# A change to a kernel

A Trainium2 kernel in raw Bass. Each change is traced through the code before it is run; then its result is given, and at the end why.

## The inputs

From the reference program:

~~~python
kernel_name = 'mk_seq_postln_d1_jaxref_r8_5f2a38'
_drawn_inputs = setup_inputs
def setup_inputs(seed: int=0):
    np.random.seed(seed)
    _w = jnp.asarray
    def _L0_attn_setup():
        import jax, jax.numpy as jnp
        import numpy as np
        import math
        B, L, D, H = (32, 64, 512, 32)
        HD = D // H
        key = jax.random.key(seed)
        ks = jax.random.split(key, 9)
        s = 1.0 / math.sqrt(D)
        return {'x': jax.random.normal(ks[0], (B, L, D), jnp.float32), 'Wq': jax.random.normal(ks[1], (D, D), jnp.float32) * s, 'bq': jax.random.normal(ks[2], (D,), jnp.float32) * s, 'Wk': jax.random.normal(ks[3], (D, D), jnp.float32) * s, 'bk': jax.random.normal(ks[4], (D,), jnp.float32) * s, 'Wv': jax.random.normal(ks[5], (D, D), jnp.float32) * s, 'bv': jax.random.normal(ks[6], (D,), jnp.float32) * s, 'Wo': jax.random.normal(ks[7], (D, D), jnp.float32) * s, 'bo': jax.random.normal(ks[8], (D,), jnp.float32) * s}
    _L0_attn_in = _L0_attn_setup()
    def _L0_ffn_setup():
        import jax, jax.numpy as jnp
        from jax import lax
        import numpy as np
        QMAX = 127.0
        key = jax.random.key(seed)
        k1, k2, k3, k4 = jax.random.split(key, 4)
        B, S, D_in, D_out = (4, 256, 512, 512)
        x = jax.random.normal(k1, (B, S, D_in), dtype=jnp.float32)
        weight_q = jax.random.randint(k2, (D_out, D_in), -127, 128, dtype=jnp.int32).astype(jnp.int8)
        weight_scale = (jax.random.uniform(k3, (D_out,), dtype=jnp.float32) + 0.5) * 0.01
        bias = jax.random.normal(k4, (D_out,), dtype=jnp.float32) * 0.02
        return {'x': x, 'weight_q': weight_q, 'weight_scale': weight_scale, 'bias': bias}
    _L0_ffn_in = _L0_ffn_setup()
    _d = {'L0_attn_x': _L0_attn_in['x'], 'L0_attn_Wq': _L0_attn_in['Wq'], 'L0_attn_bq': _L0_attn_in['bq'], 'L0_attn_Wk': _L0_attn_in['Wk'], 'L0_attn_bk': _L0_attn_in['bk'], 'L0_attn_Wv': _L0_attn_in['Wv'], 'L0_attn_bv': _L0_attn_in['bv'], 'L0_attn_Wo': _L0_attn_in['Wo'], 'L0_attn_bo': _L0_attn_in['bo'], 'L0_ffn_weight_q': _L0_ffn_in['weight_q'], 'L0_ffn_weight_scale': _L0_ffn_in['weight_scale'], 'L0_ffn_bias': _L0_ffn_in['bias']}
    _x0 = _d['L0_attn_x']
    _d['L0_attn_x'] = jax.random.normal(jax.random.fold_in(jax.random.key(seed), 1), (2, 512, 512), dtype=_x0.dtype)
    del _x0
    return _d
def setup_inputs(seed=0):
    import zlib
    import numpy as np
    out = dict(_drawn_inputs(seed))
    spreads = {}
    factors = {'L0_attn_bq': 6.112, 'L0_attn_bk': 64.0, 'L0_ffn_bias': 52.166}
    for name, (base, spread) in spreads.items():
        noise = np.random.default_rng([zlib.crc32(name.encode()), seed]).standard_normal(out[name].shape)
        drawn = base * np.exp(spread * noise) if base else spread * noise
        out[name] = jnp.asarray(drawn.astype(out[name].dtype))
    for name, factor in factors.items():
        out[name] = (out[name] * factor).astype(out[name].dtype)
    return out
~~~

## The kernel

This version passes the check below. Parts that the changes do not touch are left out, as marked.

~~~python
from contextlib import ExitStack
import concourse.bass as bass
from concourse import mybir
F32 = mybir.dt.float32
F32R = mybir.dt.float32r
BF16 = mybir.dt.bfloat16
I8 = mybir.dt.int8
I32 = mybir.dt.int32
ALU = mybir.AluOpType
ACT = mybir.ActivationFunctionType
AX = mybir.AxisListType
P = 128
B, L, D = 2, 512, 512
H, HD = 32, 16
KC = D // P
T = B * L
GH = 2
NG = H // GH
S4 = GH * B
GM = P // (GH * HD)
NB = 3
RB = NB * HD
RM = 3
HALF = P // GH
# ... lines 25 to 30 stand in the diff
BIG = -3.0e38
MAGIC = 1.5 * 2.0 ** 23
KB = 1024
Q_HI, Q_LO = slice(0, 2), 2
# ... lines 35 to 38 left out
S_BANKS = (0, 1), (4, 5), (2, 3), (6, 0), (3, 4)
T_BANKS = (2, 3), (0, 1), (4, 5), (1, 2), (5, 6)
# ... lines 41 to 47 stand in the diff
        def at(name, shape, dt, offset):
            return nc.alloc_sbuf_tensor_at(name, shape, dt, offset=base + offset)
        def sem(name):
            return ctx.enter_context(nc.semaphore(name))
        base = -(-nc.sbuf_base // 32) * 32
        ctx.enter_context(nc.sbuf_tensor("arena", [P, 220 * 256], F32))
        slots = at("slots", [P, KC, NB, 2, T], F32R, 0)
        v_all = at("v_all", [P, B * KC, D], F32, 96 * KB)
# ... lines 56 to 66 left out
        qkr = [at(f"qkr{r}", [P, 2, T], F32R, ring_at[r] * KB) for r in range(4)]
        qr, kr = [x[:, 0, :] for x in qkr], [x[:, 1, :] for x in qkr]
        probs = [at(f"probs{r}", [P, S4 * 1280], F32, (144 + 20 * r) * KB) for r in range(2)]
        sums = at("sums", [P, KC, T // 16], F32, 200 * KB)
        pv_sb = at("pv_sb", [P, 4, L], F32, 192 * KB)
# ... lines 72 to 102 stand in the diff
        negrows = [at(f"negrows{i}", [RM * S4 * KC, P], F32R, 201 * KB + 512 * i) for i in range(2)]
# ... lines 104 to 117 stand in the diff
        consts_loaded = sem("consts_loaded")
        hi_done, split_done = sem("hi_done"), sem("split_done")
        consts_done, bias_done = sem("consts_done"), sem("bias_done")
        proj_done, part_hi, parts_done, v_done = sem("proj_done"), sem("part_hi"), sem("parts_done"), sem("v_done")
        staged = [sem(f"staged{r}") for r in range(4)]
        rows_set = [sem(f"rows_set{r}") for r in range(4)]
        rings_ready, vring_ready, v_copied = sem("rings_ready"), sem("vring_ready"), sem("v_copied")
        s_ready, max_done, maxsplit = sem("s_ready"), sem("max_done"), sem("maxsplit")
        maxstep = sem("maxstep")
        mt_ready, mt_copied = sem("mt_ready"), sem("mt_copied")
        t_ready, exp_done, masked = sem("t_ready"), sem("exp_done"), sem("masked")
        pv_ready, pv_copied = sem("pv_ready"), sem("pv_copied")
        out_moved, sums_moved = [sem(f"out_moved{r}") for r in range(4)], sem("sums_moved")
        pool_step = sem("pool_step")
# ... lines 132 to 140 stand in the diff
            sem("rstd_done"), sem("x1_done"), sem("amax_done"), sem("xs_done"), sem("rs_done"))
        qa_done, ident_done, xqT_ready, xqT_done = (
            sem("qa_done"), sem("ident_done"), sem("xqT_ready"), sem("xqT_done"))
# ... lines 144 to 149 left out
        chunks = []
        for k in range(KC):
            chunks.append((WqT, k, 0, w_hi[0], w_lo[0]))
            chunks.append((xT, k, 0, x_hi[0], x_lo[0]))
        chunks += [(xT, k, L, x_hi[1], x_lo[1]) for k in range(KC)]
        chunks += [(WkT, k, 0, w_hi[1], w_lo[1]) for k in range(KC)]
# ... lines 156 to 161 stand in the diff
        def wait_all(eng, *waits):
            for x, v in waits:
                wait_pos(eng, x, v)
        def rounds(first, last, body):
            for M in range(first, last):
                for r in range(4):
# ... lines 168 to 268 stand in the diff
            for i in range(2):
                sp.wait_ge(stored[i], 16 * (T // P // 2))
        @block.tensor
        def _(pe):
# ... lines 273 to 296 left out
            def project_v(t):
# ... lines 298 to 302 left out
                    pe.wait_ge(v_done, t if t == 7 else t - 1)
                for k in range(KC):
# ... lines 305 to 311 stand in the diff
                    pe.wait_ge(max_done, 2 * (UNITS * k + u - 1))
                wait_pos(pe, exp_done, UNITS * (k - 2) + u - 1)
                if k >= 2 and u == 3:
                    pe.wait_ge(mt_copied, k)
# ... lines 316 to 322 left out
                mm.then_inc(s_ready, 1)
            def scores_t(n, r, u, last):
                k = n + 2
                if u == 0:
# ... lines 327 to 342 stand in the diff
                mm.then_inc(t_ready, 1)
            def values(n, r2, g):
# ... lines 345 to 383 left out
            step(1, 1, 0, t=False, v=False, between=V_BETWEEN[1])
            step(2, 2, 0, v=False)
            step(3, 3, 0)
# ... lines 387 to 400 stand in the diff
                pe.wait_ge(qa_done, t + 1)
                if t == 0:
# ... lines 403 to 405 left out
                for k in range(KC):
                    mm = nc.tensor.transpose(turned[:, k * P:(k + 1) * P], qa[t % 2][:, k * P:(k + 1) * P], ident_f[:, :])
                mm.then_inc(xqT_ready, 1)
            def int_layer(t):
# ... lines 410 to 412 left out
                for k in range(KC):
                    mm = nc.tensor.matmul(y2[t % 2], xqT[t % 2][:, k, :], wf[:, k, :],
# ... lines 415 to 443 stand in the diff
                src, k, _, to, _ = chunks[c]
                act.wait_ge(raw_loaded[c % 4], 16 * (c // 4 + 1))
                nc.scalar.activation(to[:, k, :], raw[c % 4][:, :], ACT.Copy).then_inc(hi_done, 1)
# ... lines 447 to 460 left out
            for c in range(EARLY, NC):
# ... lines 462 to 471 stand in the diff
                if t:
                    wait_pos(act, pv_ready, k - 3)
                    for u in range(m):
                        exps(k - 2, r % 2, u)
                if m:
                    act.wait_ge(mt_ready, k)
                    wait_pos(act, rows_set[(r + 1) % 4], 8 * (k - r) + (32 if r == 3 else 0))
                    nc.scalar.activation(negrows[(k - 1) % 2][:, :], mt_of(k - 1), ACT.Copy, scale=-1.0).then_inc(mt_copied, 1)
                if t:
# ... lines 481 to 512 stand in the diff
                                     accum_out=stat[:, 1, t:t + 1]).then_inc(sqs_done, 1)
                act.wait_ge(sqs_done, t + 1)
                nc.scalar.activation(stat[:, 2, t:t + 1], stat[:, 1, t:t + 1], ACT.Sqrt, bias=consts[:, 0:1],
                                     scale=1.0 / D).then_inc(std_done, 1)
            def quant(t):
                act.wait_ge(rs_done, t + 1)
                if t >= 2:
                    act.wait_ge(xqT_ready, t - 1)
                nc.scalar.activation(qa[t % 2][:, :], x1[t % 3][:, :], ACT.Identity, bias=consts[:, 1:2],
                                     scale=stat[:, 4, t:t + 1]).then_inc(qa_done, 1)
            def copy_T(t):
                act.wait_ge(xqT_ready, t + 1)
                if t >= 2:
                    act.wait_ge(y2_ready, t - 1)
                nc.scalar.activation(xqT[t % 2][:, :, :].rearrange("p k t -> p (k t)"), turned, ACT.Identity,
                                     bias=consts[:, 3:4]).then_inc(xqT_done, 1)
            def second(t):
                act.wait_ge(mean2_done, t + 1)
                nc.scalar.activation(sq[:, :], z2[t % 2][:, :], ACT.Square, bias=stat[:, 5, t:t + 1],
                                     accum_out=stat[:, 6, t:t + 1]).then_inc(sqs2_done, 1)
# ... lines 533 to 550 stand in the diff
            nc.vector.memset(consts[:, 1:2], MAGIC).then_inc(bias_done, 1)
            nc.vector.memset(consts[:, 3:4], -MAGIC).then_inc(bias_done, 1)
            def lo(c):
                _, k, _, h, to = chunks[c]
                dve.wait_ge(hi_done, c + 1)
                nc.vector.tensor_tensor(to[:, k, :], raw[c % 4][:, :], h[:, k, :].bitcast(F32),
                                        ALU.subtract).then_inc(split_done, 1)
# ... lines 558 to 576 left out
            def values(n):
                dve.wait_ge(proj_done, 16 + n + 1)
                nc.vector.tensor_tensor(v_all[:, n, :], banks[V_BANK[n]], bv_all[:, :],
                                        ALU.add).then_inc(v_done, 1)
            dve.wait_ge(consts_done, 3)
            def maxima(k, r, u):
                dve.wait_ge(s_ready, UNITS * k + u + 1)
                wait_pos(dve, max_done, 2 * (UNITS * k + u - 1))
                for hh in range(GH):
                    for i, b, width, col in unit(u):
                        to = masked_scores[:, (UNITS * k + u) % 2, 512 * hh + col:512 * hh + col + width]
                        op = nc.vector.tensor_tensor_reduce(
                            to, ring[:, s_banks(k, u)[hh], col:col + width], causal[:, L - width:L], 1.0, BIG,
# ... lines 590 to 608 stand in the diff
                wait_pos(dve, maxsplit, k - 1)
                for u in range(UNITS):
# ... lines 611 to 659 stand in the diff
                nc.vector.tensor_scalar(stat[:, 0, t:t + 1], stat[:, 0, t:t + 1], -1.0 / D, None,
                                        ALU.mult).then_inc(mean_done, 1)
            def over_std(t):
                dve.wait_ge(std_done, t + 1)
                nc.vector.reciprocal(stat[:, 2, t:t + 1], stat[:, 2, t:t + 1]).then_inc(rstd_done, 1)
            def normal(t):
# ... lines 666 to 671 left out
            def largest(t):
                dve.wait_ge(x1_done, t + 1)
                nc.vector.tensor_reduce(stat[:, 3, t:t + 1], x1[t % 3][:, :], AX.X, ALU.max,
                                        apply_absolute_value=True).then_inc(amax_done, 1)
            def step_size(t):
                dve.wait_ge(amax_done, t + 1)
                nc.vector.tensor_scalar(stat[:, 3, t:t + 1], stat[:, 3, t:t + 1], 1e-8, 1.0 / 127.0,
                                        ALU.max, ALU.mult).then_inc(xs_done, 1)
            def over_step(t):
                dve.wait_ge(xs_done, t + 1)
                nc.vector.reciprocal(stat[:, 4, t:t + 1], stat[:, 3, t:t + 1]).then_inc(rs_done, 1)
# ... lines 683 to 702 left out
            def minus_mean2(t):
                dve.wait_ge(z2_done, t + 1)
                nc.vector.tensor_scalar(stat[:, 5, t:t + 1], stat[:, 5, t:t + 1], -1.0 / D, None,
                                        ALU.mult).then_inc(mean2_done, 1)
            def over_std2(t):
                dve.wait_ge(std2_done, t + 1)
                nc.vector.reciprocal(stat[:, 7, t:t + 1], stat[:, 7, t:t + 1]).then_inc(rstd2_done, 1)
# ... lines 710 to 740 stand in the diff
            dve.wait_ge(stored[t % 2], 16 * (t // 2))
            nc.vector.tensor_scalar(res[t % 2][:, :], z2[t % 2][:, :], stat[:, 5, t:t + 1], stat[:, 7, t:t + 1],
                                    ALU.add, ALU.mult).then_inc(res_done, 1)
        @block.gpsimd
        def _(pool):
# ... lines 746 to 748 left out
            nc.gpsimd.affine_select(out=ident[:, :], in_=ident[:, :], compare_op=ALU.not_equal, fill=1.0, base=0,
# ... lines 750 to 755 stand in the diff
            nc.gpsimd.memset(kr[1][:, :].bitcast(F32), 1.0).then_inc(rings_ready, 1)
            nc.gpsimd.memset(kr[2][:, :].bitcast(F32), 1.0).then_inc(rings_ready, 1)
            nc.gpsimd.memset(v_ring[1][:, :, :], 1.0).then_inc(vring_ready, 1)
            def split_max(n, r2):
# ... lines 760 to 766 left out
                nc.gpsimd.tensor_copy(maxparts[r2][:, :, 1, :], rest).then_inc(maxstep, 1)
                pool.wait_ge(maxstep, 3 * n + 3)
                nc.gpsimd.tensor_tensor(maxparts[r2][:, :, 2, :], rest, maxparts[r2][:, :, 1, :],
# ... lines 770 to 777 stand in the diff
                v = probs[r2][:, off // w * w:off // w * w + S4 * w].rearrange("p (s w) -> p s w", w=w)
# ... lines 779 to 781 left out
            def step(k, r, M, m=True):
# ... lines 783 to 797 left out
            step(2, 2, 0)
            step(3, 3, 0)
# ... lines 800 to 819 stand in the diff
    from concourse.bass_utils import run_bass_kernel_spmd
# ... lines 821 to 844 left out
~~~

## The check

Each version is built for the chip and then run in the instruction-level simulator with its race detector on. The run must end, and the outputs must be finite and agree with the reference within bounds. A version can fail by a data race, a semaphore race, a deadlock, NaN or inf, wrong values, a read of memory that it has not written, or a refusal by the build. The simulator fills memory that was never written with NaN and refuses most reads of bytes that still belong to an earlier tile.

## Change 1, to the kernel above

~~~diff
--- before.py
+++ after.py
@@ -25,6 +25,7 @@
 UNITS = 5
 V_BETWEEN = {1: 0, 2: 1, 3: 2, 4: 3}, {0: 4, 1: 5, 2: 6, 3: 7}
 V_BANK = (6, 7, 6, 7, 6, 7, 6, 6)
+PARTED = NG // 2
 PV_GROUPS = (0,), (2,), (1, 3)
 PV_BETWEEN = {1: 0}
 PV_BEHIND = {3: 1, 4: 2}
@@ -41,7 +42,14 @@
 MT_BANK = 6
 FIRST_BANKS = (4, 5), (0, 1), (2, 3)
 MAX_FREES = (-1, 2, 4, 5, 7)
-EXP_FREES = (-1, -1, 0, 2, 3)
+LAST_BANKS = (0, 1), (2, 3)
+def pairs(n):
+    if n < PARTED:
+        return (n, 0), (n, 1)
+    first = PARTED + n % 4 // 2 * 4 + n % 2
+    return tuple((first + 2 * e, (n - PARTED) // 4) for e in range(2))
+GROUPS = (0, (0, 1), 3), (1, (0, 1), 7), (2, (0,), 9), (3, (0,), 11), (2, (1,), 13), (3, (1,), 15)
+PLACE = {(m, b): sum(len(GROUPS[i][1]) for i in range(g)) + bs.index(b) for g, (m, bs, _) in enumerate(GROUPS) for b in bs}
 def build(nc, xT, x, WqT, bq, WkT, bk, WvT, bv, WoT, bo, WfT, ws, fb, out):
     recips = nc.dram_tensor("recips", (KC, B, P // HD, L), F32, kind="Internal").ap()
     with ExitStack() as ctx:
@@ -72,31 +80,31 @@
         v_ring = [at(f"v_ring{r}", [P, B * KC, GH * 2 * HD], F32, (202 + 2 * r) * KB) for r in range(2)]
         late = at("late", [P, KC, 6, T], F32, 0)
         late_r = at("late_r", [P, KC, 6, T], F32R, 0)
-        wo_raw = [at(f"wo_raw{k}", [P, D], F32, (24 * (k // 2) + 8 + 2 * (k % 2)) * KB) for k in range(KC)]
-        wo_lo = at("wo_lo", [P, KC, D], F32R, 184 * KB)
-        wo_hi = at("wo_hi", [P, KC, D], F32R, 128 * KB)
-        wf = at("wf", [P, KC, D], BF16, 212 * KB)
-        wf_words = at("wf_words", [P, KC, D // 4], I32, 216 * KB)
-        bo_all = at("bo_all", [P, D], F32, 218 * KB)
+        wo_lo = at("wo_lo", [P, KC, D], F32R, 120 * KB)
+        wo_hi = at("wo_hi", [P, KC, D], F32R, 212 * KB)
+        wf = at("wf", [P, KC, D], BF16, 8 * KB)
+        wf_words = at("wf_words", [P, KC, D // 4], I32, 32 * KB)
+        bo_row = at("bo_row", [1, D], F32, 34 * KB)
         xb = at("xb", [P, T // P, D], F32, 96 * KB)
-        z = [at(f"z{i}", [P, D], F32, (144, 146, 182)[i] * KB) for i in range(3)]
-        x1 = [at(f"x1{i}", [P, D], F32, (148 + 2 * i) * KB) for i in range(3)]
-        x1b = [at(f"x1b{i}", [P, D], F32, (120 + 2 * i) * KB) for i in range(3)]
-        qa = [at(f"qa{i}", [P, D], F32, (154 + 2 * i) * KB) for i in range(2)]
-        xqT = [at(f"xqT{i}", [P, KC, P], BF16, (160 + i) * KB) for i in range(2)]
-        y = [at(f"y{i}", [P, D], F32, (162 + 2 * i) * KB) for i in range(2)]
-        z2 = [at(f"z2{i}", [P, D], F32, (166 + 2 * i) * KB) for i in range(2)]
-        res = [at(f"res{i}", [P, D], F32, (170 + 2 * i) * KB) for i in range(2)]
-        sq = at("sq", [P, D], F32, 174 * KB)
-        fb_all = at("fb_all", [P, D], F32, 176 * KB)
-        ws_all = at("ws_all", [P, D], F32, 178 * KB)
-        stat = at("stat", [P, 8, T // P], F32, 180 * KB)
+        z = [at(f"z{i}", [P, D], F32, (184 + 2 * i) * KB) for i in range(3)]
+        sq = at("sq", [P, D], F32, 190 * KB)
+        x1 = [at(f"x1{i}", [P, D], F32, (128 + 2 * i) * KB) for i in range(3)]
+        stat = at("stat", [P, 8, T // P], F32, 134 * KB)
+        qa = [at(f"qa{i}", [P, D], F32, (206 + 2 * i) * KB) for i in range(2)]
+        xqT = [at(f"xqT{i}", [P, KC, P], BF16, (210 + i) * KB) for i in range(2)]
+        y = [at(f"y{i}", [P, D], F32, (56 + 2 * i) * KB) for i in range(2)]
+        z2 = [at(f"z2{i}", [P, D], F32, (80 + 2 * i) * KB) for i in range(2)]
+        x1b = [at(f"x1b{i}", [P, D], F32, 2 * i * KB) for i in range(3)]
+        res = [at(f"res{i}", [P, D], F32, (6, 24)[i] * KB) for i in range(2)]
+        fb_all = at("fb_all", [P, D], F32, 26 * KB)
+        ws_all = at("ws_all", [P, D], F32, 28 * KB)
         causal = at("causal", [P, 512], F32, 206 * KB)
         masked_scores = at("masked_scores", [P, 2, 1024], BF16, 208 * KB)
         def sb(name, shape, dt):
             return ctx.enter_context(nc.sbuf_tensor(name, shape, dt))
         ident = sb("ident", [P, P], BF16)
         ident_f = sb("ident_f", [P, P], F32)
+        ones = sb("ones", [1, P], F32)
         rowmax = [sb(f"rowmax{i}", [P, S4, KC], F32) for i in range(2)]
         maxrest = sb("maxrest", [P, S4 * KC], F32)
         maxparts = [sb(f"maxparts{i}", [P, GH, RM, B * KC], BF16) for i in range(2)]
@@ -104,14 +112,16 @@
         consts = sb("consts", [P, 4], F32)
         ring = ctx.enter_context(nc.psum_tensor("ring", [P, 7, 512], F32))
         pv = ctx.enter_context(nc.psum_tensor("pv", [P, 512], F32))
-        rows = [ring[:, 0, :], ring[:, 1, :], pv[:, :], ring[:, 2, :], ring[:, 3, :]]
-        turned = ring[:, 4, :]
-        y2 = [ring[:, 5, :], ring[:, 6, :]]
+        rows = [ring[:, 4, :], ring[:, 5, :], ring[:, 6, :], ring[:, 0, :], pv[:, :], ring[:, 4, :], ring[:, 5, :], ring[:, 6, :]]
+        turned = ring[:, 1, :]
+        y2 = [ring[:, 2, :], ring[:, 3, :]]
         banks = [ring[:, i, :] for i in range(7)] + [pv[:, :]]
         def mt_of(n):
             return (pv[:, :] if n == 0 else ring[:, MT_BANK, :]).bitcast(BF16)[0:RM * S4 * KC, 0:P]
         def probs_at(j, hh, b):
             return 512 * hh + (1024 * b, 2048 + 1024 * b, 4096 + 256 * b, 2048 + 1024 * b + 384)[j]
+        def t_banks(n, u):
+            return T_BANKS[u] if n < NG - 2 else LAST_BANKS[(UNITS * n + u) % 2]
         def s_banks(k, u):
             return FIRST_BANKS[(UNITS * k + u) % 3] if k < 2 else S_BANKS[u]
         raw_loaded = [sem(f"raw_loaded{i}") for i in range(4)]
@@ -132,9 +142,9 @@
         recips_out, recips_in = sem("recips_out"), [[sem(f"recips_in{m}_{b}") for b in range(B)] for m in range(KC)]
         recip_done, attn_f_done, attn_hi_done, attn_done = (
             sem("recip_done"), sem("attn_f_done"), sem("attn_hi_done"), sem("attn_done"))
-        wo_loaded, late_loaded = sem("wo_loaded"), sem("late_loaded")
-        xb_loaded, scale_loaded = sem("xb_loaded"), sem("scale_loaded")
-        wo_hi_done, wo_done, wf_done, xb_done = sem("wo_hi_done"), sem("wo_done"), sem("wf_done"), sem("xb_done")
+        late_loaded, bo_loaded = sem("late_loaded"), sem("bo_loaded")
+        xb_loaded, scale_loaded = [sem(f"xb_loaded{b}") for b in range(B)], sem("scale_loaded")
+        ones_ready, wf_done = sem("ones_ready"), sem("wf_done")
         y1_ready, z_done, mean_done, sqs_done, std_done = (
             sem("y1_ready"), sem("z_done"), sem("mean_done"), sem("sqs_done"), sem("std_done"))
         rstd_done, x1_done, amax_done, xs_done, rs_done = (
@@ -156,6 +166,9 @@
         chunks += [(WvT, k, 0, w_hi[0], w_lo[0]) for k in range(KC)]
         NC = len(chunks)
         EARLY = NC - KC
+        chunks += [(WoT, k, 0, wo_hi, wo_lo) for k in range(KC)]
+        TAIL = ((0, 2, None), (1, 3, None), (2, None, None), (3, None, 0), (None, 4, 1), (None, 5, 2), (4, 6, 3), (5, 7, None),
+                (6, None, None), (7, None, 4), (None, None, 5), (None, None, 6), (None, None, 7))
         def wait_pos(eng, s, v):
             if v > 0:
                 eng.wait_ge(s, v)
@@ -168,101 +181,128 @@
                     body(4 * M + r, r, M)
         @block.sync
         def _(sp):
-            for c, (src, k, col, _, _) in enumerate(chunks):
+            def load(c):
+                src, k, col, _, _ = chunks[c]
                 if c >= 4:
                     sp.wait_ge(split_done, c - 3)
                 sp.dma_start(raw[c % 4][:, :], src[k * P:(k + 1) * P, col:col + 512]).then_inc(raw_loaded[c % 4], 16)
+            for c in range(len(chunks)):
+                load(c)
                 if c == 5:
                     sp.dma_start(bias_q[:, :], bq).then_inc(consts_loaded, 16)
                     sp.dma_start(bias_k[:, :], bk).then_inc(consts_loaded, 16)
                     sp.dma_start(bv_all[:, :], bv.partition_broadcast(P)).then_inc(consts_loaded, 16)
-            def stage(n, r, m):
+            def stage(n, r):
                 wait_pos(sp, t_ready, UNITS * (n - 3))
                 for hh in range(GH):
-                    mine, to = slice(r + 4 * hh, P, P // HD), HALF * hh
-                    sp.dma_start(qkr[r][to:to + RB, :, :].bitcast(F32),
-                                 slots[mine, m, :, :, :].bitcast(F32)).then_inc(staged[r], 16)
+                    to = HALF * hh
+                    if n < PARTED:
+                        sp.dma_start(qkr[r][to:to + RB, :, :].bitcast(F32),
+                                     slots[r + 4 * hh:P:P // HD, n // 4, :, :, :].bitcast(F32)).then_inc(staged[r], 16)
+                    else:
+                        for e, (pair, b) in enumerate(pairs(n)):
+                            sp.dma_start(qkr[r][to:to + RB, :, e * L:(e + 1) * L].bitcast(F32),
+                                         slots[pair % 4 + 4 * hh:P:P // HD, pair // 4, :, :, b * L:(b + 1) * L].bitcast(F32)
+                                         ).then_inc(staged[r], 16)
             def set_rows(n, r):
                 sp.wait_ge(mt_copied, n + 1)
                 for hh in range(GH):
                     of = slice(hh * RM * B * KC, (hh + 1) * RM * B * KC)
                     sp.dma_start(qr[r][HALF * hh + RB:HALF * hh + RB + RM, :].bitcast(F32),
                                  negrows[n % 2][of, :].bitcast(F32)).then_inc(rows_set[r], 16)
-            def move_out(n, r, m):
+            def move_out(n, r):
                 sp.wait_ge(pv_copied, n + 1)
-                for b in range(B):
-                    p = 2 * GH * HD * b + HD
-                    sp.dma_start(late[32 * r:32 * r + 32, m, 0, b * L:(b + 1) * L],
+                for e, (pair, b) in enumerate(pairs(n)):
+                    p, f = 2 * GH * HD * e + HD, 32 * (pair % 4)
+                    sp.dma_start(late[f:f + 32, pair // 4, 0, b * L:(b + 1) * L],
                                  pv_sb[p:p + GH * HD, r, :]).then_inc(out_moved[r], 16)
-            def move_sums(m):
+            def move_sums(g):
+                m, bs, n = GROUPS[g]
+                sp.wait_ge(pv_copied, n + 1)
                 for hh, p in ((0, 0), (1, 3 * HD)):
-                    sp.dma_start(sums[64 * hh:64 * hh + 64, m, :], pv_sb[p:P:64, :, :]).then_inc(sums_moved, 16)
-            def send(m0, m1):
-                sp.wait_ge(recip_done, m1)
-                for m in range(m0, m1):
-                    for hh in range(GH):
+                    if n < PARTED:
+                        sp.dma_start(sums[64 * hh:64 * hh + 64, m, :], pv_sb[p:P:64, :, :]).then_inc(sums_moved, 16)
+                    else:
+                        to, of = 64 * bs[0] + 32 * hh, n % 4 - 1
+                        sp.dma_start(sums[to:to + 32, m, :], pv_sb[p:P:64, of:of + 2, :]).then_inc(sums_moved, 16)
+            def send(g):
+                m, bs, n = GROUPS[g]
+                sp.wait_ge(recip_done, g + 1)
+                for hh in range(GH):
+                    if n < PARTED:
                         sp.dma_start(recips[m].rearrange("b (r hh) q -> hh (b r) q", hh=GH)[hh],
                                      sums[64 * hh:64 * hh + 64, m, :]).then_inc(recips_out, 16)
-            def spread(m0, m1):
-                sp.wait_ge(recips_out, 32 * m1)
-                for m in range(m0, m1):
-                    for b in range(B):
-                        sp.dma_start(late[:, m, 1, b * L:(b + 1) * L],
-                                     recips[m, b].unsqueeze(1).broadcast_to([P // HD, HD, L])).then_inc(recips_in[m][b], 16)
+                    else:
+                        of = 64 * bs[0] + 32 * hh
+                        sp.dma_start(recips[m, bs[0]].rearrange("(x hh) q -> hh x q", hh=GH)[hh],
+                                     sums[of:of + 32, m, :]).then_inc(recips_out, 16)
+            def spread(g):
+                m, bs, _ = GROUPS[g]
+                sp.wait_ge(recips_out, 32 * (g + 1))
+                for b in bs:
+                    sp.dma_start(late[:, m, 1, b * L:(b + 1) * L],
+                                 recips[m, b].unsqueeze(1).broadcast_to([P // HD, HD, L])).then_inc(recips_in[m][b], 16)
+            def load_x(b):
+                sp.dma_start(xb[:, b * KC:(b + 1) * KC, :],
+                             x[b * L:(b + 1) * L, :].rearrange("(t p) n -> p t n", p=P)).then_inc(xb_loaded[b], 16)
             for s in (*out_moved, sums_moved):
                 sp.sem_inc(s, 16)
             sp.wait_ge(parts_done, 13)
             sp.wait_ge(rings_ready, 1)
-            stage(0, 0, 0)
+            stage(0, 0)
             sp.wait_ge(rings_ready, 2)
-            stage(1, 1, 0)
+            stage(1, 1)
             sp.wait_ge(rings_ready, 3)
-            stage(2, 2, 0)
+            stage(2, 2)
             set_rows(0, 0)
             sp.wait_ge(rings_ready, 4)
-            stage(3, 3, 0)
+            stage(3, 3)
             set_rows(1, 1)
-            stage(4, 0, 1)
+            stage(4, 0)
             set_rows(2, 2)
             def step(k, r, M):
-                stage(k + 1, (r + 1) % 4, M + (1 if r == 3 else 0))
-                move_out(k - 4, r, M - 1)
-                if r == 3:
-                    move_sums(M - 1)
+                if k + 1 < NG:
+                    stage(k + 1, (r + 1) % 4)
+                move_out(k - 4, r)
+                if k in (7, 11, 13, 15):
+                    move_sums((7, 11, 13, 15).index(k))
                 set_rows(k - 1, (r + 3) % 4)
-                if 8 <= k < 8 + KC:
+                if k == 8:
                     sp.wait_ge(staged[3], 32 * 2)
-                    sp.dma_start(wo_raw[k - 8][:, :], WoT[(k - 8) * P:(k - 7) * P, :]).then_inc(wo_loaded, 16)
-            rounds(1, NG // 4 - 1, step)
-            for r in range(4):
-                k = NG - 4 + r
-                if r < 3:
-                    stage(k + 1, r + 1, KC - 1)
-                move_out(k - 4, r, KC - 2)
-                if r == 3:
-                    move_sums(KC - 2)
-                set_rows(k - 1, (r + 3) % 4)
-                if r == 1:
-                    send(0, 2)
-                if r == 2:
-                    spread(0, 2)
-            move_out(NG - 4, 0, KC - 1)
-            send(2, 3)
+                    sp.dma_start(wf_words[:, :, :], WfT.rearrange("(k p) n -> p k n", p=P)).then_inc(late_loaded, 16)
+                    sp.dma_start(bo_row[:, :], bo.unsqueeze(0)).then_inc(bo_loaded, 16)
+                if k == 9:
+                    send(0)
+                if k == 10:
+                    spread(0)
+                if k == 12:
+                    send(1)
+                if k == 14:
+                    spread(1)
+                    sp.wait_ge(v_copied, PARTED + 4)
+                    load_x(0)
+                if k == 15:
+                    send(2)
+            rounds(1, NG // 4, step)
+            spread(2)
+            move_out(NG - 4, 0)
+            send(3)
             set_rows(NG - 1, 3)
-            spread(2, 3)
-            sp.dma_start(wf_words[:, :, :], WfT.rearrange("(k p) n -> p k n", p=P)).then_inc(late_loaded, 16)
-            sp.dma_start(bo_all[:, :], bo.partition_broadcast(P)).then_inc(late_loaded, 16)
-            move_out(NG - 3, 1, KC - 1)
-            sp.wait_ge(v_copied, NG)
-            sp.dma_start(xb[:, :, :], x.rearrange("(t p) n -> p t n", p=P)).then_inc(xb_loaded, 16)
-            move_out(NG - 2, 2, KC - 1)
-            sp.wait_ge(pv_copied, NG)
-            move_sums(KC - 1)
-            move_out(NG - 1, 3, KC - 1)
-            send(KC - 1, KC)
-            spread(KC - 1, KC)
+            spread(3)
+            sp.wait_ge(attn_f_done, 4)
             sp.dma_start(fb_all[:, :], fb.partition_broadcast(P)).then_inc(scale_loaded, 16)
             sp.dma_start(ws_all[:, :], ws.partition_broadcast(P)).then_inc(scale_loaded, 16)
+            move_sums(4)
+            move_out(NG - 3, 1)
+            send(4)
+            sp.wait_ge(v_copied, NG)
+            load_x(1)
+            spread(4)
+            move_out(NG - 2, 2)
+            move_sums(5)
+            move_out(NG - 1, 3)
+            send(5)
+            spread(5)
             for t in range(T // P):
                 sp.wait_ge(res_done, t + 1)
                 sp.dma_start(out[t * P:(t + 1) * P, :], res[t % 2][:, :]).then_inc(stored[t % 2], 16)
@@ -305,7 +345,7 @@
                     project(4 + t // 4, k, t % 4, banks[V_BANK[t]])
             def scores(k, r, u):
                 if u == 0:
-                    pe.wait_ge(staged[r], 8 * (k - r) + 32)
+                    pe.wait_ge(staged[r], 32 * (k // 4 + 1) if k < PARTED else 64 * (k // 4))
                 if k < 2:
                     wait_pos(pe, max_done, 2 * (UNITS * k + u - 2))
                 else:
@@ -327,16 +367,14 @@
                     pe.wait_ge(rows_set[r], 8 * (n - r) + 32)
                 if last:
                     pe.wait_ge(max_done, 2 * UNITS * NG)
-                    pe.wait_ge(exp_done, UNITS * n + EXP_FREES[u])
+                    pe.wait_ge(exp_done, UNITS * n + u - 1)
                 else:
                     pe.wait_ge(max_done, 2 * UNITS * k + MAX_FREES[u])
-                if last and u == 4:
-                    pe.wait_ge(mt_copied, NG)
                 for i, b, width, col in unit(u):
                     j = 3 - i
                     for hh in range(GH):
                         rows_of = slice(HALF * hh, HALF * hh + RB + RM)
-                        mm = nc.tensor.matmul(ring[:, T_BANKS[u][hh], col:col + width],
+                        mm = nc.tensor.matmul(ring[:, t_banks(n, u)[hh], col:col + width],
                                               kr[r][rows_of, b * L + j * P:b * L + (j + 1) * P],
                                               qr[r][rows_of, b * L + j * P:(b + 1) * L], start=True, stop=True,
                                               skip_group_check=True)
@@ -387,14 +425,15 @@
             rounds(1, NG // 4, step)
             step(NG, 0, 0, s=False)
             step(NG + 1, 1, 0, s=False, m=None)
-            for g in range(len(PV_GROUPS)):
-                values(NG - 1, 1, g)
             def out_proj(t, m0, m1):
+                c = slice(t * P, (t + 1) * P)
+                if m0 == 0:
+                    nc.tensor.matmul(rows[t], ones[:, :], bo_row[:, :], start=True, stop=False)
                 for m in range(m0, m1):
-                    c = slice(t * P, (t + 1) * P)
+                    pe.wait_ge(attn_done, PLACE[m, t // KC] + 1)
                     for n, (a, w) in enumerate(((0, wo_hi), (1, wo_hi), (0, wo_lo))):
-                        mm = nc.tensor.matmul(rows[t % 5], late_r[:, m, 3 + a, c], w[:, m, :],
-                                              start=(m == 0 and n == 0), stop=(m == KC - 1 and n == 2))
+                        mm = nc.tensor.matmul(rows[t], late_r[:, m, 3 + a, c], w[:, m, :],
+                                              start=False, stop=(m == KC - 1 and n == 2))
                 if m1 == KC:
                     mm.then_inc(y1_ready, 1)
             def transposes(t):
@@ -415,29 +454,36 @@
                                           start=(k == 0), stop=(k == KC - 1))
                 mm.then_inc(y2_ready, 1)
             NT = T // P
+            pe.wait_ge(mt_copied, NG)
+            pe.wait_ge(bo_loaded, 16)
+            pe.wait_ge(ones_ready, 1)
+            pe.wait_ge(split_done, len(chunks))
+            for t in range(2):
+                out_proj(t, 0, KC - 1)
+            for t in range(2):
+                out_proj(t, KC - 1, KC)
+            for g in range(len(PV_GROUPS)):
+                values(NG - 1, 1, g)
             pe.wait_ge(exp_done, UNITS * NG)
-            pe.wait_ge(mt_copied, NG)
-            pe.wait_ge(wo_done, KC)
-            for m in range(KC - 1):
-                pe.wait_ge(attn_done, B * (m + 1))
-                for t in (0, 1, 3, 4, 2):
-                    if m == 0 and t == 2:
-                        pe.wait_ge(pv_copied, NG)
-                    out_proj(t, m, m + 1)
-            pe.wait_ge(attn_done, B * (KC - 1) + 1)
-            for t in range(4):
-                out_proj(t, KC - 1, KC)
-            pe.wait_ge(attn_done, B * KC)
-            out_proj(4, KC - 1, KC)
-            pe.wait_ge(wf_done, 1)
+            for t in range(2, 4):
+                out_proj(t, 0, KC)
+            pe.wait_ge(wf_done, KC)
             for t in range(NT):
                 transposes(t)
-                if t + 5 < NT:
-                    pe.wait_ge(z_done, t + 1)
-                    out_proj(t + 5, 0, 1)
+                if t == 0:
+                    pe.wait_ge(pv_copied, NG)
+                if t < 4:
+                    if t > 0:
+                        pe.wait_ge(z_done, t)
+                    out_proj(4 + t, 0, 2)
+                if t in (2, 3):
+                    for late_t in (2 * t, 2 * t + 1):
+                        if late_t < 4 + t or t == 3:
+                            out_proj(late_t, 2, 3)
                 int_layer(t)
-                if t + 5 < NT:
-                    out_proj(t + 5, 1, KC)
+                if t == 3:
+                    for late_t in range(4, NT):
+                        out_proj(late_t, KC - 1, KC)
         @block.scalar
         def _(act):
             def hi(c):
@@ -462,10 +508,14 @@
                 hi(c)
             evacuate(2)
             evacuate(3)
+            for c in range(NC, len(chunks)):
+                hi(c)
             def exps(n, r2, u):
                 act.wait_ge(t_ready, UNITS * n + u + 1)
+                if n == 1 and u == 3:
+                    act.wait_ge(split_done, len(chunks))
                 o = probs[r2][:, 1024 * u:1024 * (u + 1)].rearrange("p (h w) -> p h w", h=GH)
-                first, second = T_BANKS[u]
+                first, second = t_banks(n, u)
                 nc.scalar.activation(o, ring[:, first:second + 1, :], ACT.Exp,
                                      scale=HD ** -0.5).then_inc(exp_done, 1)
             def step(k, r, M, t=True, v=True, m=2):
@@ -481,32 +531,38 @@
                     for u in range(m, UNITS):
                         exps(k - 2, r % 2, u)
                 if v:
-                    q = (r + 1) % 4
-                    act.wait_ge(pv_ready, k - 2)
-                    act.wait_ge(out_moved[q], 8 * (k - 3 - q) + 16)
-                    act.wait_ge(sums_moved, 8 * (k - 3 - q) + 16)
-                    nc.scalar.copy(pv_sb[:, q, :], pv[:, :]).then_inc(pv_copied, 1)
+                    copy_pv(k - 3)
+                if 10 <= k < 10 + KC:
+                    whole_weights(k - 10)
+            def copy_pv(n):
+                q = n % 4
+                act.wait_ge(pv_ready, n + 1)
+                act.wait_ge(out_moved[q], 32 * (n // 4) + 16)
+                act.wait_ge(sums_moved, 32 * (n // 4 + (n >= NG - 2)) + 16)
+                nc.scalar.copy(pv_sb[:, q, :], pv[:, :]).then_inc(pv_copied, 1)
+            def whole_weights(k):
+                act.wait_ge(late_loaded, 16)
+                nc.scalar.copy(wf[:, k, :], wf_words[:, k, :].bitcast(I8)).then_inc(wf_done, 1)
             step(1, 1, 0, t=False, v=False)
             step(2, 2, 0, v=False)
             step(3, 3, 0)
             rounds(1, NG // 4, step)
             def attn_hi(m, b):
                 c = slice(b * L, (b + 1) * L)
-                act.wait_ge(attn_f_done, B * m + b + 1)
+                act.wait_ge(attn_f_done, PLACE[m, b] + 1)
                 nc.scalar.activation(late_r[:, m, 3, c], late[:, m, 5, c], ACT.Copy).then_inc(attn_hi_done, 1)
-            step(NG, 0, 0, m=2)
+            step(NG, 0, 0)
             for m in range(2):
                 for b in range(B):
                     attn_hi(m, b)
-            step(NG + 1, 1, 0, v=False, m=0)
-            for b in range(B):
-                attn_hi(2, b)
-            act.wait_ge(late_loaded, 32)
-            nc.scalar.copy(wf[:, :, :].rearrange("p k n -> p (k n)"),
-                           wf_words[:, :, :].rearrange("p k n -> p (k n)").bitcast(I8)).then_inc(wf_done, 1)
+            attn_hi(2, 0)
+            for u in range(3):
+                exps(NG - 1, 1, u)
+            attn_hi(3, 0)
+            for u in range(3, UNITS):
+                exps(NG - 1, 1, u)
+            copy_pv(NG - 2)
             nc.scalar.activation(consts[:, 2:3], consts[:, 0:1], ACT.Sqrt).then_inc(wf_done, 1)
-            for b in range(B):
-                attn_hi(KC - 1, b)
             def first(t):
                 act.wait_ge(mean_done, t + 1)
                 nc.scalar.activation(sq[:, :], z[t % 3][:, :], ACT.Square, bias=stat[:, 0, t:t + 1],
@@ -533,18 +589,24 @@
                 act.wait_ge(sqs2_done, t + 1)
                 nc.scalar.activation(stat[:, 7, t:t + 1], stat[:, 6, t:t + 1], ACT.Sqrt, bias=consts[:, 0:1],
                                      scale=1.0 / D).then_inc(std2_done, 1)
-            NT = T // P
             first(0)
             first(1)
-            for i in range(NT + 3):
-                if 0 <= i - 3:
-                    second(i - 3)
-                if i < NT:
-                    quant(i)
-                if i + 2 < NT:
-                    first(i + 2)
-                if 0 <= i - 1 < NT:
-                    copy_T(i - 1)
+            copy_pv(NG - 1)
+            for here, ahead, done in TAIL:
+                if here is None and ahead == 4:
+                    attn_hi(3, 1)
+                if done is not None:
+                    second(done)
+                if here is not None:
+                    quant(here)
+                if ahead is not None:
+                    first(ahead)
+                if here is not None and here % 4 > 0:
+                    copy_T(here - 1)
+                if here == 1:
+                    attn_hi(2, 1)
+                if ahead == 4 or done == 4:
+                    copy_T(done + 2 if ahead == 4 else 7)
         @block.vector
         def _(dve):
             nc.vector.memset(consts[:, 0:1], 1e-5).then_inc(consts_done, 1)
@@ -590,19 +652,22 @@
                             ALU.add, ALU.max, rowmax[r % 2][:, B * hh + b, i:i + 1])
                     op.then_inc(max_done, 1)
             nc.vector.tensor_copy(ident_f[:, :], ident[:, :]).then_inc(ident_done, 1)
-            def reciprocals(m0, m1):
-                dve.wait_ge(sums_moved, 32 * m1 + 16)
-                nc.vector.reciprocal(sums[:, m0:m1, :], sums[:, m0:m1, :]).then_inc(recip_done, m1 - m0)
+            def reciprocals(g):
+                m, bs, n = GROUPS[g]
+                of = slice(0, P) if n < PARTED else slice(64 * bs[0], 64 * bs[0] + 64)
+                dve.wait_ge(sums_moved, 32 * (g + 1) + 16)
+                nc.vector.reciprocal(sums[of, m, :], sums[of, m, :]).then_inc(recip_done, 1)
             def scaled(m, b):
                 c = slice(b * L, (b + 1) * L)
-                for r in range(4):
-                    dve.wait_ge(out_moved[r], 32 * (m + 1) + 16)
+                steps = [4 * m + r for r in range(4)] if m < 2 else [PARTED + 4 * b + 2 * (m - 2) + r for r in range(2)]
+                for n in steps:
+                    dve.wait_ge(out_moved[n % 4], 32 * (n // 4 + 1) + 16)
                 dve.wait_ge(recips_in[m][b], 16)
                 nc.vector.tensor_tensor(late[:, m, 5, c], late[:, m, 0, c], late[:, m, 1, c],
                                         ALU.mult).then_inc(attn_f_done, 1)
             def attn_lo(m, b):
                 c = slice(b * L, (b + 1) * L)
-                dve.wait_ge(attn_hi_done, B * m + b + 1)
+                dve.wait_ge(attn_hi_done, PLACE[m, b] + 1)
                 nc.vector.tensor_tensor(late_r[:, m, 4, c], late[:, m, 5, c], late_r[:, m, 3, c].bitcast(F32),
                                         ALU.subtract).then_inc(attn_done, 1)
             def step(k, r, M, between={}):
@@ -611,49 +676,30 @@
                     if u in between:
                         values(between[u])
                     maxima(k, r, u)
-            for k in range(4):
-                step(k, k, 0, V_BETWEEN[k] if k < 2 else {})
-            rounds(1, NG // 4 - 1, step)
-            for r in range(4):
-                step(NG - 4 + r, r, KC - 1)
-                if r == 0:
-                    reciprocals(0, 2)
-            reciprocals(2, 3)
-            for m in range(2):
-                for b in range(B):
-                    scaled(m, b)
-            dve.wait_ge(wo_loaded, 16 * KC)
-            dve.wait_ge(t_ready, UNITS * (NG - 2))
-            for k in range(KC):
-                nc.vector.tensor_copy(wo_hi[:, k, :], wo_raw[k][:, :]).then_inc(wo_hi_done, 1)
-            for k in range(KC):
-                dve.wait_ge(wo_hi_done, k + 1)
-                nc.vector.tensor_tensor(wo_lo[:, k, :], wo_raw[k][:, :], wo_hi[:, k, :].bitcast(F32),
-                                        ALU.subtract).then_inc(wo_done, 1)
-            for m in range(2):
-                for b in range(B):
-                    attn_lo(m, b)
-            for b in range(B):
-                scaled(2, b)
-            for n in (NG - 2, NG - 1):
-                dve.wait_ge(pv_ready, n + 1)
-                dve.wait_ge(out_moved[n % 4], 32 * (KC - 1) + 16)
-                dve.wait_ge(sums_moved, 32 * (KC - 1) + 16)
-                nc.vector.tensor_copy(pv_sb[:, n % 4, :], pv[:, :]).then_inc(pv_copied, 1)
-            for b in range(B):
-                attn_lo(2, b)
-            reciprocals(KC - 1, KC)
-            for b in range(B):
-                scaled(KC - 1, b)
-            for b in range(B):
-                attn_lo(KC - 1, b)
+            for k in range(2):
+                step(k, k, 0, V_BETWEEN[k])
+            for c in range(NC, len(chunks)):
+                lo(c)
+            for k in range(2, NG):
+                step(k, k % 4, k // 4)
+                if k in (8, 12, 14):
+                    reciprocals((8, 12, 14).index(k))
+            reciprocals(3)
+            early = [(0, 0), (0, 1), (1, 0), (1, 1), (2, 0)]
+            for m, b in early:
+                scaled(m, b)
+            for m, b in early:
+                attn_lo(m, b)
+            scaled(3, 0)
+            attn_lo(3, 0)
+            reciprocals(4)
             NT = T // P
             def residual(t):
                 dve.wait_ge(y1_ready, t + 1)
-                dve.wait_ge(xb_done, t + 1)
+                dve.wait_ge(xb_loaded[t // KC], 16)
                 if t >= 3:
                     dve.wait_ge(x1_done, t - 2)
-                nc.vector.scalar_tensor_tensor(out=z[t % 3][:, :], in0=rows[t % 5], scalar=0.0, in1=xb[:, t, :],
+                nc.vector.scalar_tensor_tensor(out=z[t % 3][:, :], in0=rows[t], scalar=0.0, in1=xb[:, t, :],
                                                op0=ALU.add, op1=ALU.add, accum_out=stat[:, 0, t:t + 1]).then_inc(z_done, 1)
             def minus_mean(t):
                 dve.wait_ge(z_done, t + 1)
@@ -710,31 +756,38 @@
             for t in range(2):
                 residual(t)
                 minus_mean(t)
-            for i in range(NT + 3):
-                here, ahead, after, done = i < NT, i + 2 < NT, 0 <= i - 1 < NT, i >= 3
-                if done:
-                    dequant(i - 3)
-                if here:
-                    over_std(i)
-                if done:
-                    residual2(i - 3)
-                if here:
-                    normal(i)
-                if done:
-                    minus_mean2(i - 3)
-                if here:
-                    largest(i)
-                    step_size(i)
-                if ahead:
-                    residual(i + 2)
-                if here:
-                    over_step(i)
-                if here:
-                    with_bias(i)
-                if ahead:
-                    minus_mean(i + 2)
-                if done:
-                    over_std2(i - 3)
+            for here, ahead, done in TAIL:
+                if done is not None:
+                    dequant(done)
+                if here is not None:
+                    over_std(here)
+                if done is not None:
+                    residual2(done)
+                if here is not None:
+                    normal(here)
+                if done is not None:
+                    minus_mean2(done)
+                if here is not None:
+                    largest(here)
+                    step_size(here)
+                if here is None and ahead == 4:
+                    attn_lo(3, 1)
+                if ahead is not None:
+                    residual(ahead)
+                if here is not None:
+                    over_step(here)
+                    with_bias(here)
+                if ahead is not None:
+                    minus_mean(ahead)
+                if done is not None:
+                    over_std2(done)
+                if here == 0:
+                    scaled(2, 1)
+                if here == 1:
+                    reciprocals(5)
+                    attn_lo(2, 1)
+                if here == 3:
+                    scaled(3, 1)
             t = NT - 1
             dve.wait_ge(rstd2_done, t + 1)
             dve.wait_ge(res_done, t)
@@ -750,6 +803,7 @@
                                     pattern=[[-1, P]], channel_multiplier=1).then_inc(consts_done, 1)
             nc.gpsimd.affine_select(out=causal[:, L - P:L], in_=causal[:, L - P:L], compare_op=ALU.is_ge, fill=BIG, base=0,
                                     pattern=[[-1, P]], channel_multiplier=1).then_inc(consts_done, 1)
+            nc.gpsimd.memset(ones[:, :], 1.0).then_inc(ones_ready, 1)
             pool.wait_ge(consts_done, 3)
             nc.gpsimd.memset(kr[0][:, :].bitcast(F32), 1.0).then_inc(rings_ready, 1)
             pool.wait_ge(proj_done, 16)
@@ -770,8 +824,14 @@
                                         ALU.subtract).then_inc(maxsplit, 1)
             def copy_v(n, r2):
                 wait_all(pool, (pv_ready, n - 1))
-                nc.gpsimd.tensor_copy(v_ring[r2][:, :, HD:3 * HD],
-                                      v_all[:, :, bass.ds(n * (GH * HD), GH * HD)]).then_inc(v_copied, 1)
+                if n < PARTED:
+                    nc.gpsimd.tensor_copy(v_ring[r2][:, :, HD:3 * HD],
+                                          v_all[:, :, bass.ds(n * (GH * HD), GH * HD)]).then_inc(v_copied, 1)
+                else:
+                    (pair, b), _ = pairs(n)
+                    of = v_all[:, b * KC:(b + 1) * KC, pair // 4 * P:(pair // 4 + 1) * P]
+                    nc.gpsimd.tensor_copy(v_ring[r2][:, :, HD:3 * HD].rearrange("p (e j) c -> p e j c", e=2),
+                                          of.rearrange("p j (e i c) -> p e j i c", e=2, i=2)[:, :, :, n % 2, :]).then_inc(v_copied, 1)
             def zero_later(n, r2, j, u):
                 pool.wait_ge(exp_done, UNITS * n + u)
                 off, w = probs_at(j, 0, 0), 256 if j == 2 else 512
@@ -800,20 +860,14 @@
             rounds(1, NG // 4, step)
             step(NG, 0, 0, m=False)
             step(NG + 1, 1, 0, m=False)
-            NT = T // P
-            pool.wait_ge(late_loaded, 32)
-            pool.wait_ge(xb_loaded, 16)
-            for t in range(NT):
-                nc.gpsimd.tensor_tensor(xb[:, t, :], xb[:, t, :], bo_all[:, :], ALU.add).then_inc(xb_done, 1)
             def result(t):
                 pool.wait_ge(rstd2_done, t + 1)
                 if t >= 2:
                     pool.wait_ge(stored[t % 2], 16 * (t // 2))
                 nc.gpsimd.tensor_scalar(res[t % 2][:, :], z2[t % 2][:, :], stat[:, 5, t:t + 1], stat[:, 7, t:t + 1],
                                         ALU.add, ALU.mult).then_inc(res_done, 1)
-            for i in range(NT + 3):
-                if 3 <= i < NT + 2:
-                    result(i - 3)
+            for t in range(T // P - 1):
+                result(t)
 def kernel(**inputs):
     import numpy as np
     import concourse.bacc as bacc
~~~

### Trace

1. Hunks in order.
- Constants: `PARTED` = 8, `LAST_BANKS`, `pairs`, `GROUPS`, `PLACE`.
- Arena: new offsets for `wo_hi`, `wo_lo`, `wf`, `z`, `x1`, `stat`, `qa`, `y`, `z2`, `res` and others; new `bo_row`. Outside the arena: new `ones`.
- PSUM: `rows` has eight entries; `turned` is bank 1, `y2` banks 2 and 3; `t_banks` added.
- Semaphores: `bo_loaded`, `ones_ready`, `xb_loaded[b]` arrive; `wo_*` and `xb_done` go.
- `chunks` gains Wo (24 in all); `TAIL` has 13 rows.
- SP: staging, `move_sums(g)`, `send(g)`, `spread(g)`, `load_x(b)`.
- PE: `staged` count, last exponential waits, `out_proj` with a bias row, new tail order.
- ACT: `copy_pv`, `whole_weights`, `attn_hi` by `PLACE`, tail by `TAIL`.
- DVE: `lo` for Wo, `reciprocals(g)`, `scaled`, `attn_lo`, tail by `TAIL`.
- Pool: `ones` memset, split `copy_v`, no bias add.

2. Do the pair maps agree? n=8 gives `first` = 8, pairs 8 and 10, b=0. n=9 gives 9 and 11; n=10 gives 12 and 14; n=12 gives 8 and 10 with b=1. In `copy_v`, "(e i c)" with c=32 puts pair 8 at e0,i0 and pair 10 at e1,i0, and `n % 2` picks i. `move_sums` reads 2 partitions x 2 slots x 512 = 2048 values into 32 partitions x 64, in order e then slot: pairs 8, 9, 10, 11, which `"(x hh) q -> hh x q"` expects. Consistent.

3. Do the staging counts agree? n<8 adds 32 per stage, n>=8 adds 64. For r=0, k=8 needs 32+32+64 = 128 = `64 * (k // 4)`; k=12 needs 192. Both match.

4. Do the late exponentials share banks badly? n=14, u=0 is unit 70 on (0,1), after `exp_done` >= 69, so unit 68 on (1,2) is read; unit 69 sits on (5,6). Unit 71 takes (2,3) after 70; unit 75 takes (2,3) after 74, whose own banks are (0,1). For `out_proj(0)` and `(1)` on banks 4 and 5, unit 79 already waited for `exp_done` 78, which covers unit 69, and all maxima are waited for through `max_done` 160. `rows[2]` on bank 6 follows `mt_copied` NG. `rows[3]`, `turned` and `y2` follow `pe.wait_ge(exp_done, UNITS * NG)`. `rows[4]` follows `pv_copied` NG. `rows[5]` reuses bank 4 after `z_done` 1, `rows[6]` bank 5 after 2, `rows[7]` bank 6 after 3.

5. Do the arena moves overlap live bytes? `late[m, 2]` begins at 24m+8 KB. `wf` at 8-12, `wf_words` and `bo_row` at 32-36, `y` at 56-60 and `z2` at 80-84 fill exactly those. `x1b`, `res`, `fb_all` and `ws_all` fall on planes 0 and 1 of m=0 and m=1; `sp.wait_ge(attn_f_done, 4)` guards the two loads. `load_x(0)` follows `v_copied` 12, after the last reader of b=0. What occupies 120-128 and 212-220 KB while Wo is split is in omitted lines and stays undecided.

6. Are `sums_moved` waits unambiguous? Group 2 is issued at SP k=13 and group 3 at k=15 once `pv_copied` is 12. The waits for group 2, 32*3+16 = 112, are in `copy_pv(12)` and `reciprocals(2)`. `copy_pv(11)`, the source of `pv_copied` 12, waits only for 80, and `send(2)` stands after `move_sums(3)`. No printed line orders group 3's issue behind the 112 wait, so its partial increments could help to meet it. The Trainium skill's DMA page warns of two DMAs in flight on one semaphore. This is a possible semaphore race. Groups 3 to 4 and 4 to 5 are separated by `send(3)` and `send(4)`.

7. Does the front of the tail proceed? `PLACE` is (0,0)0, (0,1)1, (1,0)2, (1,1)3, (2,0)4, (3,0)5, (2,1)6, (3,1)7. `out_proj(0..3)` need at most `attn_done` 6. DVE produces six before `reciprocals(4)`, from ACT's `attn_hi(2, 0)` and `attn_hi(3, 0)`. `values(NG - 1)` follows, and `copy_pv(14)` waits for 32*4+16 = 144, which group 3 supplies. So `y1_ready` reaches 4.

8. Walk ACT by `TAIL`. `first(0)`, `first(1)`, `copy_pv(15)`. Row 0: `quant(0)`, `first(2)`. Row 1: `quant(1)`, `first(3)`, `copy_T(0)`, `attn_hi(2,1)`. Row 2: `quant(2)`, `copy_T(1)`. Row 3: `second(0)`, `quant(3)`, `copy_T(2)`. Row 4 is `(None, 4, 1)`: `attn_hi(3, 1)`, `second(1)`, `first(4)`, and only then `copy_T(done + 2 if ahead == 4 else 7)` = `copy_T(3)`. No earlier row issues `copy_T(3)`, since `here % 4 > 0` with here=3 gives 2.

9. What does `first(4)` need? `act.wait_ge(mean_done, t + 1)` = 5, from `minus_mean(4)`, which follows `residual(4)`: `dve.wait_ge(y1_ready, t + 1)` = 5. Only `if m1 == KC: mm.then_inc(y1_ready, 1)` raises it. After t=0..3, the first such call for t=4 is in the PE tail:
`int_layer(t)`
`if t == 3: for late_t in range(4, NT): out_proj(late_t, KC - 1, KC)`.
The earlier calls `out_proj(4 + t, 0, 2)` and `out_proj(late_t, 2, 3)` do not have m1 == KC. So `y1_ready` 5 comes after `int_layer(3)` on PE.

10. What does `int_layer(3)` need? Its matmul reads `xqT[t % 2][:, k, :]`, the output of `copy_T(3)`. The guard is in the left-out lines 410 to 412, but `copy_T` signals by `xqT_done` and nothing else printed on PE waits for it. With that guard PE waits for `copy_T(3)`; ACT holds it behind `first(4)`; `first(4)` waits for DVE; DVE waits for `y1_ready` 5 from PE behind `int_layer(3)`. The cycle closes on every schedule. The Trainium skill's PSUM page gives ACT as strict FIFO, and MATMULs keep program order, so no reordering breaks it. Without such a guard the read of `xqT` would itself be unordered.

11. Could the remaining tail release it? `attn_hi(3, 1)` precedes `first(4)`, and DVE's `attn_lo(3, 1)` precedes `residual(4)`, so `attn_done` 8 is not the blocker. Pool's `result` and SP's stores supply neither semaphore. Nothing else increments `y1_ready` or `xqT_done`.

12. Weighing: step 6 is an ordering hole that counts only if the detector treats two same-queue DMAs as unordered; it would be met earlier. Steps 8 to 10 are a wait cycle among ACT, PE and DVE, certain on every schedule given the natural guard in `int_layer`. The forecast is a hang in the tail at `first(4)`, with the semaphore race as second choice.

Verdict before the run: it deadlocks (chance of passing: 6 in 100).

### Result

The version failed with a semaphore race.

~~~text
SemaphoreRace: SP (I-336) increments semaphore 139:sums_moved from 112 to 128 and is not ordered after DVE (I-3154)'s wait for it >= 112, which can be met by SP (I-311) (incremented it to 96), SP (I-312) (incremented it to 112) and also by SP (I-312) (incremented it to 112) and this update: on hardware the wait may pass after either.
~~~

## Trying a fix

Step 6 found it: DVE's I-3154 is `reciprocals(2)`, waiting for 112; SP's I-311 and I-312 are group 2, I-336 is group 3. SP must see 112 before I-336, which also covers `copy_pv(12)` and `copy_pv(13)`. The cycle of steps 8 to 10 remains, so `copy_T(3)` moves before `first(4)`.

~~~diff
--- before.py
+++ after.py
@@ -220,4 +220,5 @@
                 m, bs, n = GROUPS[g]
                 sp.wait_ge(pv_copied, n + 1)
+                sp.wait_ge(sums_moved, 32 * g + 16)
                 for hh, p in ((0, 0), (1, 3 * HD)):
                     if n < PARTED:
@@ -600,4 +601,6 @@
                 if here is not None:
                     quant(here)
+                if ahead == 4:
+                    copy_T(3)
                 if ahead is not None:
                     first(ahead)
@@ -606,6 +609,6 @@
                 if here == 1:
                     attn_hi(2, 1)
-                if ahead == 4 or done == 4:
-                    copy_T(done + 2 if ahead == 4 else 7)
+                if done == 4:
+                    copy_T(7)
         @block.vector
         def _(dve):
~~~

The SP wait totals are 16, 48, 80, 112, 144 and 176, each already supplied by SP's first `sem_inc` and the earlier groups, so group 3 follows every increment that a wait for 112 counts. `copy_T(3)` needs only `xqT_ready` 4 and `y2_ready` 2, both available before `first(4)`, so `int_layer(3)` can release `y1_ready` 5. The remaining risk is an arena overlap or a guard in left-out lines; a pass is more likely than not. Chance of passing: 72 in 100.

The patched version passed the check.

The passing run shows the race gone and the tail ending. The hang forecast in steps 8 to 10 was never run alone, so the `copy_T(3)` move is not proven by itself, and the patched version was not run on a chip. The SP wait cures the race. It adds order only for group 3, whose issue now stays behind group 2's landing; the overlap of those two groups is given up.

## Why change 1 failed

For a wait for at least a count, an increment that the wait did not count but that could help to meet it must be ordered after the wait or after the increments which that wait counted; the message shows that I-336 is ordered after neither. The Trainium skill's DMA page gives the ground: two DMAs in flight on one semaphore can fill a count early. Before the change, `send(2, 3)` waited for `recip_done` 3 ahead of `move_sums(KC - 1)`. On a chip DVE could take reciprocals of sums not yet landed, likely seldom, since group 2 is issued two SP steps earlier.

The trace in hindsight. Step 6 found the exact pair and the missing order, though its list of the waits for 112 leaves out `copy_pv(13)`, for which `32 * (13 // 4) + 16` is also 112. Step 12 went wrong: it called this a hole "that counts only if the detector treats two same-queue DMAs as unordered", although the DMA page says that completion is not FIFO per issuing engine. It also conceded that the hole "would be met earlier", then ranked the later hang first.

Step 6's verdict on groups 3 to 4 holds. `send(3)` follows `reciprocals(3)`, which waited for 144, so group 4's increments come after those that `copy_pv(14)` counts, and that is enough even without an order after its wait.

The hang of steps 8 to 10 is likely real, but no run showed it: the race ended the first run, and the patched version issues `copy_T(3)` before `first(4)`. The forecast also rests on a wait for `xqT_done` in `int_layer`, whose lines 410 to 412 are left out.

To carry over. When a change splits DMA groups that share one counting semaphore, check that the issuer of each group is ordered after every wait for the earlier count, or after the increments which those waits count; here a `send` that supplies this, or a wait on the semaphore itself, does so when it precedes the next `move_sums`. Rank such a hole ahead of a hang that lies later in the program.
